# A change to a kernel

A Trainium2 kernel in raw Bass. Each change is traced through the code before it is run; then its result is given, and at the end why.

## The inputs

The reference program's inputs, by name, type and shape:

~~~text
x: float32 [2, 1024, 256]
ctx_1024: float32 [2, 77, 256]
L0_attn_Wq: float32 [256, 256]
L0_attn_bq: float32 [256]
L0_attn_Wk: float32 [256, 256]
L0_attn_bk: float32 [256]
L0_attn_Wv: float32 [256, 256]
L0_attn_bv: float32 [256]
L0_attn_q_scale: float32 [16]
L0_attn_q_bias: float32 [16]
L0_attn_k_scale: float32 [16]
L0_attn_k_bias: float32 [16]
L0_attn_v_scale: float32 [16]
L0_attn_v_bias: float32 [16]
L0_attn_Wo: float32 [256, 256]
L0_attn_bo: float32 [256]
L0_xattn_Wq: float32 [256, 256]
L0_xattn_bq: float32 [256]
L0_xattn_Wk: float32 [256, 256]
L0_xattn_bk: float32 [256]
L0_xattn_Wv: float32 [256, 256]
L0_xattn_bv: float32 [256]
L0_xattn_Wo: float32 [256, 256]
L0_xattn_bo: float32 [256]
L0_ffn_router_w: float32 [8, 256]
L0_ffn_router_b: float32 [8]
L0_ffn_expert_w: float32 [8, 256, 256]
L0_ffn_expert_b: float32 [8, 256]
L1_attn_qkv_w: float32 [256, 768]
L1_attn_qkv_b: float32 [768]
L1_attn_out_w: float32 [256, 256]
L1_attn_out_b: float32 [256]
L1_xattn_Wq: float32 [256, 256]
L1_xattn_bq: float32 [256]
L1_xattn_Wk: float32 [256, 256]
L1_xattn_bk: float32 [256]
L1_xattn_Wv: float32 [256, 256]
L1_xattn_bv: float32 [256]
L1_xattn_gamma: float32 [256]
L1_xattn_beta: float32 [256]
L1_ffn_Wr: float32 [256, 8]
L1_ffn_br: float32 [8]
L1_ffn_W1: float32 [8, 256, 1024]
L1_ffn_b1: float32 [8, 1024]
L1_ffn_W2: float32 [8, 1024, 256]
L1_ffn_b2: float32 [8, 256]
~~~

## The kernel

This version passes the check below. Parts that the changes do not touch are left out, as marked.

~~~python
from contextlib import ExitStack
import concourse.bass as bass
from concourse import mybir
F32 = mybir.dt.float32
BF16 = mybir.dt.bfloat16
I32 = mybir.dt.int32
U32 = mybir.dt.uint32
ALU = mybir.AluOpType
ACT = mybir.ActivationFunctionType
AX = mybir.AxisListType
P = 128
B, S, D = 2, 1024, 256
KD = D // P
NH, HD = 16, 16
T = B * S // P
TB = T // B
C = 77
E, F = 8, 1024
KF = F // P
BANK = 512
G = 4
NG = NH // G
NU = B * NG
SLOT = 32
# ... lines 25 to 32 left out
SCALE = HD ** -0.5
TOPK = 32
LOWEST = -3.0e38
# ... lines 36 to 42 left out
    def f32(self, n):
        a = self.at
        self.at += n
        assert self.at <= self.size, (self.at, self.size)
        return self.arena[:, a:a + n]
    def bf16(self, n):
        return self.f32((n + 1) // 2).bitcast(BF16)
def fills(causal):
    out = []
    for i in range(TB):
        keys = (i + 1) * P if causal else S
        for k in range(0, keys, BANK):
            out.append((i, k // BANK, min(BANK, keys - k)))
    return out
def build(nc, a, out):
# ... lines 58 to 64 stand in the diff
            return sems[name]
        SIZE = 53200
        arena = ctx.enter_context(nc.sbuf_tensor("arena", [P, SIZE], F32))
        PS = ctx.enter_context(nc.psum_tensor("banks", [P, 8, BANK], F32))
        R = Region(arena, SIZE)
        def scratch(name, shape, dt=F32):
            return nc.dram_tensor(name, shape, dt, kind="Internal").ap()
        parts_dram = [scratch(f"parts{l}", [2, NPART, B * D, S], BF16) for l in range(2)]
        v_dram = [scratch(f"v{l}", [NU, P, TB, G * SLOT]) for l in range(2)]
        o_dram = [scratch(f"o{l}", [B * D, S]) for l in range(2)]
# ... lines 75 to 80 left out
        hT = R.f32(KD * B * S).rearrange("p (k n) -> p k n", k=KD)
        ident = R.f32(P)
# ... lines 83 to 90 left out
        std = R.f32(T)
        rstd = R.f32(T)
# ... lines 93 to 99 stand in the diff
        b_out = [R.f32(D) for _ in range(2)]
        b_qk1 = R.f32(4)
        ln_scale = R.f32(3 * HD).rearrange("p (s d) -> p s d", s=3)
        ln_bias = R.f32(3 * HD).rearrange("p (s d) -> p s d", s=3)
        cmean = R.f32(9 * NH)
        xb_out = R.f32(D)
        gamma, beta = R.f32(D), R.f32(D)
        xq_b = [R.f32(KD) for _ in range(2)]
# ... lines 108 to 120 stand in the diff
                        ("L0_xattn_Wq", 0), ("L1_xattn_Wq", 1), ("L0_xattn_Wo", 0)]
# ... lines 122 to 128 stand in the diff
            ZW = 2048
            zero_tile = R.f32(ZW)
            tmp = R.f32(P)
            @block.sync
            def _(sp):
                def load(dst, src, name):
                    sp.dma_start(dst, src).then_inc(sem(name), 16)
                for b in range(B):
                    for t in range(0, TB, 4):
                        load(x[:, b * TB + t:b * TB + t + 4, :],
# ... lines 139 to 166 left out
                for l in range(2):
                    rows = xs_dram[l].rearrange("(p r) d -> p (r d)", p=P)
                    for n0 in range(0, NS * D, ZW):
                        w = min(ZW, NS * D - n0)
                        sp.dma_start(rows[:, n0:n0 + w], zero_tile[:, 0:w]).then_inc(sem("xs_clear"), 16)
            @block.gpsimd
            def _(pool):
                pool.memset(zero_tile, 0.0).then_inc(sem("zeroed"), 1)
                pool.memset(tmp, 0.0).then_inc(sem("const"), 1)
# ... lines 176 to 185 stand in the diff
                          allow_small_or_imprecise_dtypes=True).then_inc(sem("const"), 1)
                pool.wait_ge(sem("const"), 10)
                pool.affine_select(out=ident, in_=tmp, compare_op=ALU.not_equal, fill=1.0, base=0,
                                   pattern=[[-1, P]], channel_multiplier=1).then_inc(sem("const"), 1)
                pool.affine_select(out=hmask, in_=hmask, compare_op=ALU.is_ge, fill=0.0, base=0,
                                   pattern=[[-HD, 8]], channel_multiplier=1).then_inc(sem("const"), 1)
                pool.affine_select(out=upper, in_=onesb, compare_op=ALU.is_gt, fill=0.0, base=0,
                                   pattern=[[1, P]], channel_multiplier=-1).then_inc(sem("const"), 1)
                pool.affine_select(out=future, in_=tmp, compare_op=ALU.is_ge, fill=MASKED, base=0,
# ... lines 195 to 206 stand in the diff
            @block.vector
            def _(dve):
                dve.wait_ge(sem("w0_in"), W0_IN)
                flat = w_qkv[0].rearrange("p k (h d) -> p (k h) d", d=HD)
                dve.tensor_reduce(cmean, flat, AX.X, ALU.add).then_inc(sem("centre"), 1)
                dve.wait_ge(sem("centre"), 1)
                dve.tensor_scalar(cmean, cmean, 1.0 / HD, None, ALU.mult).then_inc(sem("centre"), 1)
                dve.wait_ge(sem("centre"), 2)
                dve.tensor_tensor(flat, flat, cmean.unsqueeze(2).to_broadcast([P, 9 * NH, HD]),
                                  ALU.subtract).then_inc(sem("centre"), 1)
            @block.tensor
            def _(pe):
                pe.wait_ge(sem("const"), CONST)
                pe.wait_ge(sem("xw_in"), XW_IN)
                for n in range(len(xw_names)):
                    if n >= 2:
                        pe.wait_ge(sem("xwT"), n - 1)
# ... lines 224 to 234 left out
                pe.wait_ge(sem("xwT"), len(xw_names))
# ... lines 236 to 256 left out
            def _(dve):
                dve.wait_ge(sem("const"), CONST)
                for n in range(len(xw_names)):
                    dve.wait_ge(sem("xwT_ps"), n + 1)
                    src = PS[:, n % 2, 0:KD * D].rearrange("p (k n) -> p k n", k=KD)
                    if n < 4:
                        dve.tensor_copy(xw_t[n], src).then_inc(sem("xwT"), 1)
# ... lines 264 to 270 stand in the diff
                for l in range(2):
                    for half in range(KD):
                        dve.wait_ge(sem("kt_ps"), n + 1)
                        if n:
                            dve.wait_ge(sem("kblk"), n * B)
                        dve.tensor_scalar(kt_raw[:, 0, :], PS[:, 3 + n % 2, 0:B * C], xk_b[l][:, half:half + 1], None,
                                          ALU.add).then_inc(sem("kt"), 1)
# ... lines 278 to 280 left out
                                              hmask.unsqueeze(2).to_broadcast([P, 8, C]), ALU.mult).then_inc(sem("kblk"), 1)
                        n += 1
                n = 0
                for l in range(2):
                    for b in range(B):
                        dve.wait_ge(sem("vx_ps"), n + 1)
                        if n:
                            dve.wait_ge(sem("xv"), n)
                        dst = xv[l][0:C, b, :, 0:HD]
                        dve.tensor_tensor(vx_raw[0:C], PS[0:C, 5 + n % 2, 0:D], xv_b[l][0:C], ALU.add).then_inc(sem("vx"), 1)
                        dve.wait_ge(sem("vx"), n + 1)
                        if l == 1:
                            dve.tensor_tensor(vx_mask[0:C], vx_raw[0:C], vx_raw[0:C], ALU.is_equal).then_inc(sem("vxm"), 1)
                            dve.wait_ge(sem("vxm"), b + 1)
                            dve.copy_predicated(dst, vx_mask[0:C].rearrange("p (h d) -> p h d", h=NH),
                                                vx_raw[0:C].rearrange("p (h d) -> p h d", h=NH)).then_inc(sem("xv"), 1)
                        else:
# ... lines 298 to 313 stand in the diff
                dve.wait_ge(sem(x_sem), x_val)
                for t in range(T):
# ... lines 316 to 320 left out
                dve.tensor_scalar(std, mv[:, :, 1], LN_EPS, None, ALU.add).then_inc(sem(s + "_var"), 1)
# ... lines 322 to 326 left out
                                      ALU.mult).then_inc(sem(s + "_h"), 1)
            @block.scalar
            def _(act):
                act.wait_ge(sem(s + "_var"), 1)
                act.activation(std, std, ACT.Sqrt).then_inc(sem(s + "_std"), 1)
                for t in range(T):
                    act.wait_ge(sem(s + "_tr"), t + 1)
                    act.copy(hT[:, :, t * P:(t + 1) * P],
                             PS[:, 6 + t % 2, 0:KD * P].rearrange("p (k n) -> p k n", k=KD)).then_inc(sem(s + "_hT"), 1)
            @block.tensor
            def _(pe):
                pe.wait_ge(sem("const"), CONST)
                for t in range(T):
                    pe.wait_ge(sem(s + "_h"), t + 1)
                    if t >= 2:
                        pe.wait_ge(sem(s + "_hT"), t - 1)
                    for k in range(KD):
                        mm = pe.transpose(PS[:, 6 + t % 2, k * P:(k + 1) * P], h[:, t, k * P:(k + 1) * P], ident)
                    mm.then_inc(sem(s + "_tr"), 1)
        def add_bias(block, s, bias, wsem, wval):
            @block.gpsimd
            def _(pool):
                pool.wait_ge(sem(s + "_h"), T)
                pool.wait_ge(sem(wsem), wval)
                pool.tensor_tensor(x, x, bias.unsqueeze(1).to_broadcast([P, T, D]), ALU.add).then_inc(sem(s + "_xb"), 1)
        def split_chunks(s, R_parts, u_bufs, source, dest):
            def act_part(act, i):
                if i < 16:
                    ps, bias, ready, val = source(i)
                    act.wait_ge(sem(ready), val)
                    if i >= 3:
# ... lines 358 to 364 stand in the diff
                    act.activation(dest(i - 1, 1), src, ACT.Identity).then_inc(sem(s + "_s2"), 1)
            def pool_part(pool, i):
                if i < 16:
                    pool.wait_ge(sem(s + "_s1"), i + 1)
                    pool.tensor_tensor(u_bufs[i % 3], u_bufs[i % 3], dest(i, 0), ALU.subtract).then_inc(sem(s + "_r1"), 1)
                if i >= 1 and i - 1 < 16:
                    pool.wait_ge(sem(s + "_s2"), i)
                    pool.wait_ge(sem(s + "_r1"), i)
                    pool.tensor_tensor(dest(i - 1, 2), u_bufs[(i - 1) % 3], dest(i - 1, 1), ALU.subtract).then_inc(sem(s + "_s3"), 1)
# ... lines 374 to 376 left out
            sp.wait_ge(sem(s + "_s1"), 8 * (b + 1))
# ... lines 378 to 383 left out
        def qkv0(block):
# ... lines 385 to 395 left out
            def dest(i, n):
                return parts[i // TB][:, n, :, (i % TB) * P:(i % TB + 1) * P]
# ... lines 398 to 414 left out
                        pe.wait_ge(sem(s + "_n"), t + 1)
                        if t >= 2:
                            pe.wait_ge(sem(s + "_s1"), t - 1)
# ... lines 418 to 442 left out
                        dve.reciprocal(ss[t % 4], ss[t % 4]).then_inc(sem(s + "_rs"), 1)
            @block.scalar
            def _(act):
                for i in range(T):
                    act.wait_ge(sem(s + "_var"), i + 1)
                    act.activation(ss[i % 4], ss[i % 4], ACT.Sqrt).then_inc(sem(s + "_std"), 1)
                    if i >= 4:
                        act_split(act, i - 4)
                for i in range(T - 4, T + 1):
                    act_split(act, i)
# ... lines 453 to 459 left out
                    pool.wait_ge(sem(s + "_rs"), t + 1)
# ... lines 461 to 466 left out
                                       ALU.add).then_inc(sem(s + "_n"), 1)
# ... lines 468 to 484 left out
            def _(sp):
                for t in range(T):
                    sp.wait_ge(sem(s + "_v"), t + 1)
                    b = t // TB
                    sp.dma_start(v_dram[0][b * NG:(b + 1) * NG, :, t % TB, :].rearrange("g p n -> p g n"),
                                 vt[t % 2].rearrange("p (g j) s -> p g (j s)", g=NG)).then_inc(sem(f"{s}_vst{t % 2}"), 16)
                    if t == TB + 5:
                        store_parts(sp, s, 0, 0, parts)
                store_parts(sp, s, 0, 1, parts)
        def qkv1(block):
# ... lines 495 to 499 left out
            def where(i):
                b, m, half = i // 8, (i % 8) // 2, i % 2
                return b, m, half
            def source(i):
                b, m, half = where(i)
                return PS[:, 4 + i % 2, :], b_qk1[:, m:m + 1], s + "_ps", i + 1
            def dest(i, n):
                b, m, half = where(i)
                return parts[b][:, n, m, half * BANK:(half + 1) * BANK]
# ... lines 509 to 511 left out
                pe.wait_ge(sem("w_in"), W_IN)
# ... lines 513 to 516 left out
                        pe.wait_ge(sem(s + "_s1"), i - 1)
# ... lines 518 to 529 left out
            def _(act):
                act.wait_ge(sem("w_in"), W_IN)
                for i in range(17):
                    act_split(act, i)
            @block.gpsimd
            def _(pool):
                pool.wait_ge(sem("e0_x"), T)
                for v in vt:
                    pool.memset(v[:, :, HD:SLOT], 1.0).then_inc(sem(s + "_vpad"), 1)
                for i in range(17):
                    pool_split(pool, i)
            @block.vector
            def _(dve):
                dve.wait_ge(sem("w_in"), W_IN)
# ... lines 544 to 553 left out
            def _(sp):
                for t in range(T):
                    sp.wait_ge(sem(s + "_v"), t + 1)
                    b = t // TB
                    sp.dma_start(v_dram[1][b * NG:(b + 1) * NG, :, t % TB, :].rearrange("g p n -> p g n"),
                                 vt[t % 2].rearrange("p (g j) s -> p g (j s)", g=NG)).then_inc(sem(f"{s}_vst{t % 2}"), 16)
                for b in range(B):
                    store_parts(sp, s, 1, b, parts)
        def attention(block, l, causal):
# ... lines 563 to 659 left out
            def pv(pe, u, r, kt):
# ... lines 661 to 664 left out
                for bank in range(2):
                    c0, c1 = max(lo, bank * BANK), (bank + 1) * BANK
# ... lines 667 to 675 left out
                pe.wait_ge(sem("const"), CONST)
# ... lines 677 to 706 left out
            def _(act):
                def unit(u):
                    for st in range(STEPS):
# ... lines 710 to 716 left out
                        act.activation(prob[st % PR][:, lo:S], score[st % 2][:, lo:S], ACT.Exp,
                                       scale=SCALE).then_inc(sem(s + "_exp"), 1)
# ... lines 719 to 722 left out
            def _(dve):
# ... lines 724 to 731 left out
                def maxima(u):
                    for f in range(NF):
                        j, i, kb, w = unit_fills[f]
# ... lines 735 to 761 left out
        def project(block, l):
            s, at, lns = f"p{l}", f"a{l}", ("ln0", "ln3")[l]
# ... lines 764 to 772 left out
                sp.dma_start(OT, o_dram[l].rearrange("(c p) t -> p c t", p=P)).then_inc(sem(s + "_ot"), 16)
# ... lines 774 to 785 left out
                dve.wait_ge(sem(s + "_ot"), 16)
# ... lines 787 to 791 left out
                    dve.wait_ge(sem(s + "_y"), t + 1)
                    dve.tensor_tensor(x[:, t, :], x[:, t, :], PS[:, t % 2, 0:D], ALU.add).then_inc(sem(s + "_x"), 1)
            @block.tensor
            def _(pe):
                for t in range(T):
# ... lines 797 to 800 left out
                    if t == 0:
                        pe.wait_ge(sem("w_in"), W_IN)
                    for k in range(KD):
                        mm = pe.matmul(PS[:, t % 2, 0:D], OT[:, b * KD + k, (t % TB) * P:(t % TB + 1) * P],
                                       w_out[l][:, k, :], start=(k == 0), stop=(k == KD - 1))
                    mm.then_inc(sem(s + "_y"), 1)
# ... lines 807 to 1002 stand in the diff
                                     z_dram[b].rearrange("h t p d -> (h t p d)").rearrange("(t p d) -> p t d", t=TB, p=P)
                                     ).then_inc(sem(f"{s}_z{b}"), 16)
                @block.vector
                def _(dve):
                    for b in range(B):
                        dve.wait_ge(sem(f"{s}_z{b}"), 16)
                        for t in range(b * TB, (b + 1) * TB):
                            dve.tensor_tensor(h[:, t, :], h[:, t, :], z[:, t, :], ALU.add).then_inc(sem(s + "_hz"), 1)
# ... lines 1011 to 1028 left out
                def _(act):
                    act.wait_ge(sem(s + "_var2"), 1)
                    act.activation(std, std, ACT.Sqrt).then_inc(sem(s + "_std2"), 1)
                @block.gpsimd
                def _(pool):
                    for t in range(T):
                        pool.wait_ge(sem(s + "_n2"), t + 1)
                        pool.tensor_tensor(h[:, t, :], h[:, t, :], gamma, ALU.mult).then_inc(sem(s + "_g2"), 1)
                        pool.wait_ge(sem(s + "_g2"), t + 1)
                        pool.tensor_tensor(h[:, t, :], h[:, t, :], beta, ALU.add).then_inc(sem(s + "_gb"), 1)
        def moe(block, l, free_sem, free_val):
            s, lns = f"e{l}", ("ln2", "ln5")[l]
# ... lines 1041 to 1140 left out
                def _(act):
                    for e in range(E):
                        act.wait_ge(sem(s + "_wep"), e + 1)
                        act.copy(WeT[:, e * KD * D:(e + 1) * KD * D], PS[:, 4 + e % 2, :]).then_inc(sem(s + "_weT"), 1)
            @block.scalar
            def _(act):
                act.wait_ge(sem(s + "_ld"), 1)
                act.activation(tb, ta, ACT.Exp).then_inc(sem(s + "_le"), 1)
# ... lines 1149 to 1221 left out
            def _(pool):
                pool.wait_ge(sem(s + "_pos"), 1)
                pool.wait_ge(sem("xs_clear"), 16 * 2 * -(-NS * D // 2048))
                pool.wait_ge(sem(lns + "_h"), T)
                for t in range(T):
                    pool.indirect_dma_start(
                        out=xs_dram[l], out_offset=bass.IndirectOffsetOnAxis(ap=posi[:, t:t + 1], axis=0),
# ... lines 1229 to 1231 left out
                for t in range(T):
                    if t >= NY:
                        pool.wait_ge(sem(s + "_x"), t - NY + 1)
# ... lines 1235 to 1243 stand in the diff
                with eng.Fori(1, NS // 2) as i:
                    body(eng, i * 2, 0, 2, i)
                    body(eng, i * 2 + 1, 1, 3, i)
                body(eng, NS - 1, 0, 2, NS // 2)
# ... lines 1248 to 1267 left out
            def _(pe):
# ... lines 1269 to 1274 left out
                def body(pe, st, r, used, n):
# ... lines 1276 to 1284 left out
                    if not big:
                        if used > 1:
                            pe.wait_ge(sem(s + "_yb"), st - 1)
                        ps = PS[:, 2 + r, 0:D]
                        for k in range(KD):
                            pe.matmul(ps, xsT[r][:, k, :], WeT[:, bass.ds(e * (KD * D) + k * D, D)], start=(k == 0), stop=False)
                        pe.matmul(ps, onesb[0:NPART, :], b1[:, bass.ds(e * D, D)], start=False, stop=True).then_inc(sem(s + "_y"), 1)
# ... lines 1292 to 1294 left out
                    for half in range(2):
                        ps = PS[:, 2 + half, :]
# ... lines 1297 to 1310 left out
                    ps = PS[:, 6, 0:D]
                    for k in range(KF):
                        pe.matmul(ps, h1T[0][:, k, :], W2[:, bass.ds(e * (KF * D) + k * D, D)], start=(k == 0), stop=False)
                    pe.matmul(ps, onesb[0:NPART, :], b2[:, bass.ds(e * D, D)], start=False, stop=True).then_inc(sem(s + "_y"), 1)
                tiles(pe, body)
            @block.scalar
            def _(act):
                def body(act, st, r, used, n):
# ... lines 1319 to 1323 left out
                    act.wait_ge(sem(s + "_y"), st + 1)
# ... lines 1325 to 1329 left out
            def _(dve):
                if big:
                    def body(dve, st, r, used, n):
                        dve.wait_ge(sem(s + "_h1tp"), st + 1)
                        dve.tensor_copy(h1T[0].rearrange("p (a k) n -> p a (k n)", a=2), PS[:, 4:6, :]).then_inc(sem(s + "_h1T"), 1)
                    tiles(dve, body)
                for t in range(T):
                    dve.wait_ge(sem(f"{s}_yg{t % NY}"), 16 * (t // NY + 1))
                    dve.scalar_tensor_tensor(out=x[:, t, :], in0=yg[t % NY], scalar=gate[:, t:t + 1], in1=x[:, t, :],
                                             op0=ALU.mult, op1=ALU.add).then_inc(sem(s + "_x"), 1)
# ... lines 1340 to 1364 left out
            def _(sp):
                for t in range(T):
                    sp.wait_ge(sem("e1_x"), t + 1)
                    sp.dma_start(out[t // TB, (t % TB) * P:(t % TB + 1) * P, :], x[:, t, :]).then_inc(sem("out"), 16)
                sp.wait_ge(sem("out"), 16 * T)
# ... lines 1370 to 1384 left out
~~~

## The check

Each version is built for the chip and then run in the instruction-level simulator with its race detector on. The run must end, and the outputs must be finite and agree with the reference within bounds. A version can fail by a data race, a semaphore race, a deadlock, NaN or inf, wrong values, a read of memory that it has not written, or a refusal by the build. The simulator fills memory that was never written with NaN and refuses most reads of bytes that still belong to an earlier tile.

## Change 1, to the kernel above

~~~diff
--- before.py
+++ after.py
@@ -58,7 +58,7 @@
     ctx = ExitStack()
     with ctx:
         sems = {}
-        KEPT = ("const", "w_in", "xw_in", "kblk", "xv", "xwo", "xs_clear", "x_in", "out", "e0_x")
+        KEPT = ("const", "w_in", "xw_in", "kblk", "xv", "xs_clear", "x_in", "out", "e0_x")
         def sem(name):
             if name not in sems:
                 sems[name] = nc.alloc_semaphore(name)
@@ -93,7 +93,6 @@
         count = R.f32(32)
         order = R.f32(E)
         hmask = R.f32(8)
-        pick = R.f32(NG * D).rearrange("p (g n) -> p g n", g=NG)
         base_mark = R.at
         w_qkv = [R.f32(3 * 3 * D).rearrange("p (k n) -> p k n", k=3) for _ in range(2)]
         w_out = [R.f32(KD * D).rearrange("p (k n) -> p k n", k=KD) for _ in range(2)]
@@ -108,13 +107,13 @@
         xk_b = [R.f32(KD) for _ in range(2)]
         xv_b = [R.f32(D) for _ in range(2)]
         xwqT = [R.f32(KD * D).rearrange("p (k n) -> p k n", k=KD) for _ in range(2)]
-        xwo = R.f32(NG * D).rearrange("p (g n) -> p g n", g=NG)
+        xwo = R.f32(KD * D).rearrange("p (k n) -> p k n", k=KD)
         ctxT = R.f32(KD * B * C).rearrange("p (k n) -> p k n", k=KD)
         kblk = [R.f32(B * KD * 8 * C).rearrange("p (b k j c) -> p b k j c", b=B, k=KD, j=8) for _ in range(2)]
         xv = [R.f32(B * NH * SLOT).rearrange("p (b h s) -> p b h s", b=B, h=NH) for _ in range(2)]
         work_mark = R.at
         W0_IN, XW_IN, W_IN = 16 * 12, 16 * (8 + 2 * 5), 16 * 13
-        CONST = 33
+        CONST = 17
         def prepare(block):
             R.at = work_mark
             xw_names = [("L0_xattn_Wk", 0), ("L0_xattn_Wv", 0), ("L1_xattn_Wk", 1), ("L1_xattn_Wv", 1),
@@ -122,7 +121,6 @@
             xw_raw = [R.f32(KD * D).rearrange("p (k n) -> p k n", k=KD) for _ in xw_names]
             xw_t = [R.f32(KD * D).rearrange("p (k n) -> p k n", k=KD) for _ in range(4)]
             ctx_raw = R.f32(B * D).rearrange("p (b d) -> p b d", b=B)
-            ctx_wo = R.f32(KD * D).rearrange("p (k n) -> p k n", k=KD)
             kt_raw = R.f32(KD * B * C).rearrange("p (k n) -> p k n", k=KD)
             vx_raw = R.f32(D)
             vx_mask = R.f32(D).bitcast(I32)
@@ -176,10 +174,9 @@
                 pool.memset(onesf, 1.0).then_inc(sem("const"), 1)
                 pool.memset(onesb, 1.0).then_inc(sem("const"), 1)
                 pool.memset(hmask, 1.0).then_inc(sem("const"), 1)
-                pool.memset(pick.rearrange("p g n -> p (g n)"), 0.0).then_inc(sem("const"), 1)
-                pool.memset(xwo.rearrange("p g n -> p (g n)"), 0.0).then_inc(sem("const"), 1)
                 for l in range(2):
-                    pool.memset(xv[l].rearrange("p b h s -> p (b h s)"), 0.0).then_inc(sem("const"), 1)
+                    pool.memset(xv[l][:, :, :, 0:HD], 0.0).then_inc(sem("const"), 1)
+                    pool.memset(xv[l][:, :, :, HD:SLOT], 1.0).then_inc(sem("const"), 1)
                 pool.iota(count, pattern=[[1, 32]], base=0, channel_multiplier=0,
                           allow_small_or_imprecise_dtypes=True).then_inc(sem("const"), 1)
                 pool.iota(order, pattern=[[-1, E]], base=E, channel_multiplier=0,
@@ -195,12 +192,7 @@
                                    pattern=[[-1, P]], channel_multiplier=1).then_inc(sem("const"), 1)
                 pool.affine_select(out=futureT, in_=tmp, compare_op=ALU.is_ge, fill=MASKED, base=0,
                                    pattern=[[1, P]], channel_multiplier=-1).then_inc(sem("const"), 1)
-                for j in range(G):
-                    for g in range(NG):
-                        blk = pick[:, g, (g * G + j) * HD:(g * G + j + 1) * HD]
-                        pool.affine_select(out=blk, in_=blk, compare_op=ALU.not_equal, fill=1.0, base=-SLOT * j,
-                                           pattern=[[-1, HD]], channel_multiplier=1).then_inc(sem("const"), 1)
-                pool.wait_ge(sem("const"), 15 + 16)
+                pool.wait_ge(sem("const"), 15)
                 pool.affine_select(out=hmask, in_=hmask, compare_op=ALU.is_ge, fill=0.0, base=HD - 1,
                                    pattern=[[HD, 8]], channel_multiplier=-1).then_inc(sem("const"), 1)
                 pool.tensor_copy(identb, ident).then_inc(sem("const"), 1)
@@ -264,7 +256,7 @@
                     elif n < 6:
                         dve.tensor_copy(xwqT[n - 4], src).then_inc(sem("xwT"), 1)
                     else:
-                        dve.tensor_copy(ctx_wo, src).then_inc(sem("xwT"), 1)
+                        dve.tensor_copy(xwo, src).then_inc(sem("xwT"), 1)
                 dve.wait_ge(sem("ctxT_ps"), 1)
                 dve.tensor_copy(ctxT, PS[:, 2, 0:KD * B * C].rearrange("p (k n) -> p k n", k=KD)).then_inc(sem("ctxT"), 1)
                 n = 0
@@ -298,16 +290,6 @@
                             dve.tensor_copy(dst, vx_raw[0:C].rearrange("p (h d) -> p h d", h=NH)).then_inc(sem("xv"), 1)
                         n += 1
                 dve.wait_ge(sem("xv"), 2 * B)
-            wo_rows = scratch("wo_rows", [D, D])
-            @block.sync
-            def _(sp):
-                sp.wait_ge(sem("xwT"), len(xw_names))
-                sp.dma_start(wo_rows.rearrange("(k p) n -> p k n", p=P), ctx_wo).then_inc(sem("wo_st"), 16)
-                sp.wait_ge(sem("wo_st"), 16)
-                sp.wait_ge(sem("const"), CONST)
-                for j in range(G):
-                    src = wo_rows.rearrange("(g j d) n -> j d g n", g=NG, j=G)
-                    sp.dma_start(xwo[SLOT * j:SLOT * j + HD], src[j]).then_inc(sem("xwo"), 16)
         def ln(block, s, x_sem, x_val, transposed=True):
             @block.vector
             def _(dve):
@@ -358,7 +340,7 @@
                         act.wait_ge(sem(s + "_s3"), i - 2)
                     kw = {} if bias is None else {"bias": bias}
                     act.activation(u_bufs[i % 3], ps, ACT.Identity, **kw).then_inc(sem(s + "_u"), 1)
-                    act.activation(dest(i, 0), ps if not isinstance(ps, tuple) else ps[0], ACT.Identity, **kw).then_inc(sem(s + "_s1"), 1)
+                    act.activation(dest(i, 0), ps, ACT.Identity, **kw).then_inc(sem(s + "_s1"), 1)
                 if i >= 1 and i - 1 < 16:
                     act.wait_ge(sem(s + "_r1"), i)
                     src = u_bufs[(i - 1) % 3]
@@ -807,196 +789,259 @@
         def cross(block, l, top):
             s, lns = f"x{l}", ("ln1", "ln4")[l]
             R.at = work_mark
-            HC = 4 * C
-            cell = R.f32(1)
+            cell = R.f32(2 * 10).rearrange("p (r n) -> p r n", r=2)
             qt = [R.f32(KD * P).rearrange("p (k n) -> p k n", k=KD) for _ in range(2)]
             sc = [R.f32(NH * C).rearrange("p (h c) -> p h c", h=NH) for _ in range(2)]
-            left = [R.f32(NH * C).rearrange("p (h c) -> p h c", h=NH) for _ in range(2)]
             ex = [R.f32(NH * C).rearrange("p (h c) -> p h c", h=NH) for _ in range(2)]
+            left = [R.f32(NH * C).rearrange("p (h c) -> p h c", h=NH) for _ in range(2)] if top else None
             m8 = [R.f32(NH * 8 * 4).rearrange("p (r h e) -> p r h e", r=4, h=NH) for _ in range(2)]
             rs = [R.f32(NH) for _ in range(2)]
             wT = [R.f32(NH * P).rearrange("p (h n) -> p h n", h=NH) for _ in range(2)]
             ot = [R.f32(NG * P).rearrange("p (g n) -> p g n", g=NG) for _ in range(2)]
-            wo = xwo if l == 0 else pick
+            cx = [R.f32(D) for _ in range(2)]
+            ct = [R.f32(KD * P).rearrange("p (k n) -> p k n", k=KD) for _ in range(2)]
             if l == 1:
                 z_dram = scratch("z", [B, NH, TB, P, HD])
-                zb = [R.f32(D) for _ in range(2)]
                 z = R.f32(T * D).rearrange("p (t d) -> p t d", t=T)
-            WITH = 1 if top else 0
+            GROUPS = ((0, 6, 0, 0), (6, 2, 1, 0), (8, 4, 1, 2 * C), (12, 4, 2, 0))
+            OUTS = ((0, 0, 2, 6 * C), (12 * C, 2, 1, 4 * C))
+            QB, WB, OB, TB7 = 3, 4, 6, 7
+            NLAG = 2 if top else 3
+            def late(v):
+                return not isinstance(v, int) or v > 0
+            def inside(t):
+                return not isinstance(t, int) or 0 <= t < T
             def each(body):
-                def run(eng, b):
-                    if b == 0:
-                        body(eng, 0, 0, 0, 0, 0)
-                        body(eng, 0, 1, 1, 1, 0)
-                        with eng.Fori(1, TB // 2) as i:
-                            body(eng, 0, i * 2, 0, 2, i)
-                            body(eng, 0, i * 2 + 1, 1, 3, i)
-                    else:
-                        with eng.Fori(TB // 2, TB) as i:
-                            body(eng, 1, i * 2, 0, 2, i)
-                            body(eng, 1, i * 2 + 1, 1, 3, i)
+                def run(eng):
+                    for t in range(-1, 4):
+                        body(eng, t, t % 2)
+                    with eng.Fori(2, 7) as i:
+                        body(eng, i * 2, 0)
+                        body(eng, i * 2 + 1, 1)
+                    for t in range(14, T + 3):
+                        body(eng, t, t % 2)
                 return run
-            def cols(t):
-                return slice(t * P, (t + 1) * P) if isinstance(t, int) else bass.ds(t * P, P)
-            def pe_front(pe, b, t, r, used):
-                if used:
-                    pe.wait_ge(sem(s + "_y"), t)
-                    if used > 0:
-                        pe.wait_ge(sem(s + "_xd"), t)
-                for half in range(KD):
-                    for k in range(KD):
-                        mm = pe.matmul(PS[:, 6, half * P:(half + 1) * P], xwqT[l][:, k, half * P:(half + 1) * P],
-                                       hT[:, k, cols(t)], start=(k == 0), stop=(k == KD - 1))
-                mm.then_inc(sem(s + "_q"), 1)
-                pe.wait_ge(sem(s + "_qt"), t * KD + KD)
-                if used:
-                    pe.wait_ge(sem(s + "_scout"), t)
-                for c in range(4):
-                    kb = kblk[l][:, b, c // 2, (c % 2) * 4:(c % 2) * 4 + 4, :]
-                    mm = pe.matmul(PS[:, c, 0:HC], qt[r][:, c // 2, :], kb.rearrange("p j c -> p (j c)"),
-                                   start=True, stop=True)
-                mm.then_inc(sem(s + "_s"), 1)
-            def pe_back(pe, b, t, r, used):
-                pe.wait_ge(sem(s + "_w"), t + 1)
-                for c in range(4):
-                    if used or c >= 2:
-                        pe.wait_ge(sem(s + "_wt"), t * 4 + c - 1)
-                    for j in range(4):
-                        mm = pe.transpose(PS[0:C, 4 + c % 2, j * P:(j + 1) * P], ex[r][:, c * 4 + j, :], ident)
-                    mm.then_inc(sem(s + "_wtp"), 1)
-                pe.wait_ge(sem(s + "_wt"), t * 4 + 4)
-                if used:
-                    pe.wait_ge(sem(s + "_ot"), t)
-                for g in range(NG):
-                    for j in range(G):
-                        mm = pe.matmul(PS[SLOT * j:SLOT * (j + 1), 7, g * P:(g + 1) * P], xv[l][0:C, b, g * G + j, :],
-                                       wT[r][0:C, g * G + j, :], start=True, stop=True)
-                mm.then_inc(sem(s + "_op"), 1)
-                pe.wait_ge(sem(s + "_ot"), t + 1)
-                for g in range(NG):
-                    mm = pe.matmul(PS[:, 6, 0:D], ot[r][:, g, :], wo[:, g, :], start=(g == 0), stop=(g == NG - 1))
-                mm.then_inc(sem(s + "_y"), 1)
             @block.tensor
             def _(pe):
                 pe.wait_ge(sem(lns + "_hT"), T)
                 pe.wait_ge(sem("kblk"), 4 * B)
                 pe.wait_ge(sem("xv"), 2 * B)
-                pe.wait_ge(sem("xwo"), 16 * G)
-                def body(eng, b, t, r, used, n):
-                    pe_front(eng, b, t, r, used)
-                    pe_back(eng, b, t, r, used)
-                run = each(body)
-                for b in range(B):
-                    run(pe, b)
+                def query(t, r):
+                    if late(t - 4) and l == 0:
+                        pe.wait_ge(sem(s + "_xd"), t - 4)
+                    if late(t):
+                        pe.wait_ge(sem(s + "_qt"), t * KD)
+                    for half in range(KD):
+                        for k in range(KD):
+                            mm = pe.matmul(PS[:, QB, half * P:(half + 1) * P], xwqT[l][:, k, half * P:(half + 1) * P],
+                                           hT[:, k, t * P:(t + 1) * P], start=(k == 0), stop=(k == KD - 1))
+                    mm.then_inc(sem(s + "_q"), 1)
+                def scores(t, r, b):
+                    pe.wait_ge(sem(s + "_qt"), t * KD + KD)
+                    if late(t):
+                        pe.wait_ge(sem(s + "_scout"), t * 2)
+                    for h0, hn, bank, col in GROUPS:
+                        kb = kblk[l][:, b, h0 // 8, h0 % 8:h0 % 8 + hn, :]
+                        mm = pe.matmul(PS[:, bank, col:col + hn * C], qt[r][:, h0 // 8, :],
+                                       kb.rearrange("p j c -> p (j c)"), start=True, stop=True)
+                    mm.then_inc(sem(s + "_s"), 1)
+                def turn_weights(t, r, c):
+                    if c == 0:
+                        pe.wait_ge(sem(s + "_w"), t + 1)
+                    if late(t * 4 + c - 1):
+                        pe.wait_ge(sem(s + "_wt"), t * 4 + c - 1)
+                    for j in range(4):
+                        mm = pe.transpose(PS[0:C, WB + c % 2, j * P:(j + 1) * P], ex[r][:, c * 4 + j, :], ident)
+                    mm.then_inc(sem(s + "_wtp"), 1)
+                def context(t, r, b):
+                    pe.wait_ge(sem(s + "_wt"), t * 4 + 4)
+                    if late(t):
+                        pe.wait_ge(sem(s + "_ot"), t)
+                    for g in range(NG):
+                        for j in range(G):
+                            mm = pe.matmul(PS[SLOT * j:SLOT * (j + 1), OB, g * P:(g + 1) * P], xv[l][0:C, b, g * G + j, :],
+                                           wT[r][0:C, g * G + j, :], start=True, stop=True)
+                    mm.then_inc(sem(s + "_op"), 1)
+                def turn_context(t, r):
+                    pe.wait_ge(sem(s + "_ot"), t + 1)
+                    if late(t):
+                        pe.wait_ge(sem(s + "_n"), t)
+                    for g in range(NG):
+                        mm = pe.transpose(PS[:, TB7, g * P:(g + 1) * P], ot[r][:, g, :], ident)
+                    mm.then_inc(sem(s + "_otp"), 1)
+                def output(t, r):
+                    pe.wait_ge(sem(s + "_n"), t + 1)
+                    if late(t):
+                        pe.wait_ge(sem(s + "_xd"), t)
+                    if late(min(t + 5, T) * KD):
+                        pe.wait_ge(sem(s + "_qt"), min(t + 5, T) * KD)
+                    for k in range(KD):
+                        mm = pe.transpose(PS[:, QB, k * P:(k + 1) * P], cx[r][:, k * P:(k + 1) * P], ident)
+                    mm.then_inc(sem(s + "_ctp"), 1)
+                    pe.wait_ge(sem(s + "_ct"), t + 1)
+                    for k in range(KD):
+                        mm = pe.matmul(PS[:, QB, D:2 * D], ct[r][:, k, :], xwo[:, k, :], start=(k == 0), stop=(k == KD - 1))
+                    mm.then_inc(sem(s + "_y"), 1)
+                for t in range(-1, T + 3):
+                    r, o = t % 2, (t + 1) % 2
+                    if inside(t + 1):
+                        query(t + 1, o)
+                    if inside(t - 1):
+                        turn_weights(t - 1, o, 0)
+                        turn_weights(t - 1, o, 1)
+                    if inside(t + 1):
+                        scores(t + 1, o, (t + 1) // TB)
+                    if inside(t - 1):
+                        turn_weights(t - 1, o, 2)
+                        turn_weights(t - 1, o, 3)
+                        context(t - 1, o, (t - 1) // TB)
+                    if inside(t - 2):
+                        turn_context(t - 2, r)
+                    if inside(t - 3) and l == 0:
+                        output(t - 3, o)
             @block.scalar
             def _(act):
-                def body(act, b, t, r, used, n):
+                def queries(t, r):
                     act.wait_ge(sem(s + "_q"), t + 1)
                     for half in range(KD):
-                        act.activation(qt[r][:, half, :], PS[:, 6, half * P:(half + 1) * P], ACT.Identity,
+                        act.activation(qt[r][:, half, :], PS[:, QB, half * P:(half + 1) * P], ACT.Identity,
                                        bias=xq_b[l][:, half:half + 1]).then_inc(sem(s + "_qt"), 1)
-                    if top:
-                        act.wait_ge(sem(s + "_s"), t + 1)
-                        if used > 1:
-                            act.wait_ge(sem(s + "_d"), t - 1)
-                            act.wait_ge(sem(s + "_topped"), (t - 1) * NH)
-                        act.copy(sc[r].rearrange("p (c j) k -> p c (j k)", c=4), PS[:, 0:4, 0:HC]).then_inc(sem(s + "_scout"), 1)
-                    act.wait_ge(sem(s + "_d"), t + 1)
-                    act.activation(ex[r], ex[r], ACT.Exp, scale=SCALE if top else 1.0).then_inc(sem(s + "_e"), 1)
-                    for c in range(4):
-                        act.wait_ge(sem(s + "_wtp"), t * 4 + c + 1)
-                        act.copy(wT[r][0:C, c * 4:c * 4 + 4, :], PS[0:C, 4 + c % 2, :].rearrange("p (j n) -> p j n", j=4)
-                                 ).then_inc(sem(s + "_wt"), 1)
-                run = each(body)
-                for b in range(B):
-                    run(act, b)
+                def copy_weights(t, r, c):
+                    act.wait_ge(sem(s + "_wtp"), t * 4 + c + 1)
+                    if late(t - 1):
+                        act.wait_ge(sem(s + "_op"), t - 1)
+                    act.copy(wT[r][0:C, c * 4:c * 4 + 4, :], PS[0:C, WB + c % 2, :].rearrange("p (j n) -> p j n", j=4)
+                             ).then_inc(sem(s + "_wt"), 1)
+                def body(act, t, r):
+                    o = 1 - r
+                    if top and inside(t - 1):
+                        act.wait_ge(sem(s + "_d2"), t)
+                        act.activation(left[o], left[o], ACT.Exp, scale=SCALE).then_inc(sem(s + "_e2"), 1)
+                    if inside(t + 1):
+                        queries(t + 1, o)
+                    if inside(t - 1):
+                        copy_weights(t - 1, o, 0)
+                        copy_weights(t - 1, o, 1)
+                    if top and inside(t + 1):
+                        act.wait_ge(sem(s + "_s"), t + 2)
+                        if late(t):
+                            act.wait_ge(sem(s + "_d"), t)
+                            act.wait_ge(sem(s + "_k0"), t * NH)
+                        for c0, bank, nb, w in OUTS:
+                            act.copy(sc[o].rearrange("p h c -> p (h c)")[:, c0:c0 + nb * w].rearrange("p (a n) -> p a n", a=nb),
+                                     PS[:, bank:bank + nb, 0:w]).then_inc(sem(s + "_scout"), 1)
+                    if inside(t - 1):
+                        copy_weights(t - 1, o, 2)
+                        copy_weights(t - 1, o, 3)
+                    if inside(t):
+                        act.wait_ge(sem(s + "_d"), t + 1)
+                        act.activation(ex[r], ex[r], ACT.Exp, scale=SCALE if top else 1.0).then_inc(sem(s + "_e"), 1)
+                    if inside(t - 1):
+                        act.wait_ge(sem(s + "_op"), t)
+                        if late(t - 2):
+                            act.wait_ge(sem(s + "_otp"), t - 2)
+                        act.copy(ot[o], PS[:, OB, :].rearrange("p (g n) -> p g n", g=NG)).then_inc(sem(s + "_ot"), 1)
+                    if l == 0 and inside(t - 3):
+                        act.wait_ge(sem(s + "_ctp"), t - 2)
+                        if late(t - 4):
+                            act.wait_ge(sem(s + "_y"), t - 4)
+                        act.copy(ct[o], PS[:, QB, 0:D].rearrange("p (k n) -> p k n", k=KD)).then_inc(sem(s + "_ct"), 1)
+                each(body)(act)
             @block.gpsimd
             def _(pool):
-                def body(pool, b, t, r, used, n):
-                    pool.wait_ge(sem(s + "_m"), (t + 1) * (NH if top else 1))
-                    if top:
-                        pool.wait_ge(sem(s + "_scout"), t + 1)
-                    if used > 1:
-                        pool.wait_ge(sem(s + "_wtp"), (t - 1) * 4)
-                    src = m8[r][:, 0, :, 0:1]
-                    pool.tensor_tensor(ex[r], sc[r], src.to_broadcast([P, NH, C]), ALU.subtract).then_inc(sem(s + "_d"), 1)
-                    if top:
-                        pool.wait_ge(sem(s + "_rs"), t + 1)
-                        pool.tensor_tensor(ex[r], ex[r], rs[r].unsqueeze(2).to_broadcast([P, NH, C]), ALU.mult).then_inc(sem(s + "_w"), 1)
-                run = each(body)
-                for b in range(B):
-                    run(pool, b)
+                def less_max(dst, src, r):
+                    return pool.tensor_tensor(dst, src, m8[r][:, 0, :, 0:1].to_broadcast([P, NH, C]), ALU.subtract)
+                def body(pool, t, r):
+                    o = 1 - r
+                    if top and inside(t - 1):
+                        pool.wait_ge(sem(s + "_topped"), t * NH)
+                        less_max(left[o], left[o], o).then_inc(sem(s + "_d2"), 1)
+                        pool.wait_ge(sem(s + "_e2"), t)
+                        pool.wait_ge(sem(s + "_e"), t)
+                        pool.tensor_tensor(ex[o], ex[o], left[o], ALU.subtract).then_inc(sem(s + "_w"), 1)
+                    if inside(t):
+                        pool.wait_ge(sem(s + "_m"), (t + 1) * (NH if top else 1))
+                        if late(t - 1):
+                            pool.wait_ge(sem(s + "_wtp"), (t - 1) * 4)
+                        less_max(ex[r], sc[r], r).then_inc(sem(s + "_d"), 1)
+                each(body)(pool)
             @block.vector
             def _(dve):
                 if l == 0:
                     dve.wait_ge(sem("ln1_xb"), 1)
-                def back(dve, t, r, used, n):
-                    dve.wait_ge(sem(s + "_op"), t + 1)
-                    dve.tensor_copy(ot[r], PS[:, 7, :].rearrange("p (g n) -> p g n", g=NG)).then_inc(sem(s + "_ot"), 1)
-                    dve.wait_ge(sem(s + "_y"), t + 1)
-                    if l == 0:
-                        row = x[:, t, :] if isinstance(t, int) else x[:, bass.ds(t, 1), :].rearrange("p a d -> p (a d)")
-                        dve.tensor_tensor(row, row, PS[:, 6, 0:D], ALU.add).then_inc(sem(s + "_xd"), 1)
-                    else:
-                        if used > 1:
-                            dve.wait_ge(sem(f"{s}_zst{r}"), 16 * n)
-                        dve.tensor_copy(zb[r], PS[:, 6, 0:D]).then_inc(sem(s + "_xd"), 1)
-                def body(dve, b, t, r, used, n):
+                else:
+                    dve.wait_ge(sem(lns + "_h"), T)
+                def largest(t, r):
                     hn = t * NH
-                    if top:
-                        dve.wait_ge(sem(s + "_scout"), t + 1)
-                        if used > 1:
-                            dve.wait_ge(sem(s + "_d"), t - 1)
-                        dve.memset(cell, 0.0)
-                        for k in range(4):
-                            if k:
-                                dve.wait_ge(sem(f"{s}_k{k - 1}"), hn + NH)
-                                dve.memset(cell, 0.0)
-                            for hd in range(NH):
-                                src = (sc if k == 0 else left)[r][:, hd, :]
-                                dve.max(m8[r][:, k, hd, :], src).then_inc(sem(s + "_m" if k == 0 else f"{s}_m{k}"), 1)
-                            dve.wait_ge(sem(s + "_m" if k == 0 else f"{s}_m{k}"), hn + NH)
-                            dve.memset(cell, 0.0)
-                            for hd in range(NH):
-                                src = (sc if k == 0 else left)[r][:, hd, :]
-                                dve.match_replace(out=left[r][:, hd, :], in_to_replace=m8[r][:, k, hd, :], in_values=src,
-                                                  imm_value=LOWEST).then_inc(sem(f"{s}_k{k}" if k < 3 else s + "_topped"), 1)
-                        dve.wait_ge(sem(s + "_topped"), hn + NH)
-                        dve.wait_ge(sem(s + "_e"), t + 1)
-                        dve.scalar_tensor_tensor(out=ex[r], in0=left[r], scalar=LOWEST, in1=ex[r], op0=ALU.is_equal,
-                                                 op1=ALU.mult).then_inc(sem(s + "_sel"), 1)
-                        dve.wait_ge(sem(s + "_sel"), t + 1)
-                    else:
-                        dve.wait_ge(sem(s + "_s"), t + 1)
-                        if used > 1:
-                            dve.wait_ge(sem(s + "_d"), t - 1)
-                        dve.tensor_scalar(sc[r].rearrange("p (c j) k -> p c (j k)", c=4), PS[:, 0:4, 0:HC], -3.4028234e38, None,
-                                          ALU.max).then_inc(sem(s + "_scout"), 1)
-                        dve.wait_ge(sem(s + "_scout"), t + 1)
-                        dve.tensor_reduce(m8[r][:, 0, :, 0], sc[r], AX.X, ALU.max).then_inc(sem(s + "_m"), 1)
-                        dve.wait_ge(sem(s + "_e"), t + 1)
-                    dve.tensor_reduce(rs[r], ex[r], AX.X, ALU.add).then_inc(sem(s + "_sum"), 1)
+                    dve.wait_ge(sem(s + "_scout"), t * 2 + 2)
+                    dve.memset(cell[:, r, 8:9], 0.0)
+                    if late(t - 1):
+                        dve.wait_ge(sem(s + "_w"), t - 1)
+                        dve.memset(cell[:, r, 9:10], 0.0)
+                    for k in range(4):
+                        if k:
+                            dve.wait_ge(sem(f"{s}_k{k - 1}"), hn + NH)
+                            dve.memset(cell[:, r, 2 * k:2 * k + 1], 0.0)
+                        for hd in range(NH):
+                            src = (sc if k == 0 else left)[r][:, hd, :]
+                            dve.max(m8[r][:, k, hd, :], src).then_inc(sem(s + "_m" if k == 0 else f"{s}_m{k}"), 1)
+                        dve.wait_ge(sem(s + "_m" if k == 0 else f"{s}_m{k}"), hn + NH)
+                        dve.memset(cell[:, r, 2 * k + 1:2 * k + 2], 0.0)
+                        for hd in range(NH):
+                            src = (sc if k == 0 else left)[r][:, hd, :]
+                            dve.match_replace(out=left[r][:, hd, :], in_to_replace=m8[r][:, k, hd, :], in_values=src,
+                                              imm_value=LOWEST).then_inc(sem(f"{s}_k{k}" if k < 3 else s + "_topped"), 1)
+                def maxima(t, r):
+                    dve.wait_ge(sem(s + "_s"), t + 1)
+                    if late(t - 1):
+                        dve.wait_ge(sem(s + "_d"), t - 1)
+                    for c0, bank, nb, w in OUTS:
+                        dve.tensor_scalar(sc[r].rearrange("p h c -> p (h c)")[:, c0:c0 + nb * w].rearrange("p (a n) -> p a n", a=nb),
+                                          PS[:, bank:bank + nb, 0:w], -3.4028234e38, None, ALU.max).then_inc(sem(s + "_scout"), 1)
+                    dve.wait_ge(sem(s + "_scout"), t * 2 + 2)
+                    dve.tensor_reduce(m8[r][:, 0, :, 0], sc[r], AX.X, ALU.max).then_inc(sem(s + "_m"), 1)
+                def normalize(t, r):
+                    o = PS[:, TB7, :].rearrange("p (h s) -> p h s", h=NH)
+                    dve.wait_ge(sem(s + "_otp"), t + 1)
+                    dve.tensor_scalar(rs[r], o[:, :, HD], 1e-30, None, ALU.max).then_inc(sem(s + "_sum"), 1)
                     dve.wait_ge(sem(s + "_sum"), t + 1)
                     dve.reciprocal(rs[r], rs[r]).then_inc(sem(s + "_rs"), 1)
-                    if not top:
-                        dve.wait_ge(sem(s + "_rs"), t + 1)
-                        dve.tensor_tensor(ex[r], ex[r], rs[r].unsqueeze(2).to_broadcast([P, NH, C]), ALU.mult).then_inc(sem(s + "_nrm"), 1)
-                        dve.wait_ge(sem(s + "_nrm"), t + 1)
+                    dve.wait_ge(sem(s + "_rs"), t + 1)
+                    if late(t - 1):
+                        if l == 0:
+                            dve.wait_ge(sem(s + "_ctp"), t - 1)
+                        else:
+                            dve.wait_ge(sem(f"{s}_zst{r}"), (t - r) * 8)
+                    dve.tensor_tensor(cx[r].rearrange("p (h d) -> p h d", h=NH), o[:, :, 0:HD],
+                                      rs[r].unsqueeze(2).to_broadcast([P, NH, HD]), ALU.mult).then_inc(sem(s + "_n"), 1)
+                def body(dve, t, r):
+                    o = 1 - r
+                    if inside(t):
+                        if top:
+                            largest(t, r)
+                        else:
+                            maxima(t, r)
+                    if inside(t - NLAG):
+                        normalize(t - NLAG, r if NLAG == 2 else o)
+                    if not top and inside(t):
+                        dve.wait_ge(sem(s + "_e"), t + 1)
                         dve.tensor_scalar(ex[r], ex[r], 0.0, None, ALU.max).then_inc(sem(s + "_w"), 1)
-                    back(dve, t, r, used, t // 2 if isinstance(t, int) else n)
-                run = each(body)
-                for b in range(B):
-                    run(dve, b)
+                    if l == 0 and inside(t - 3):
+                        dve.wait_ge(sem(s + "_y"), t - 2)
+                        row = x[:, t - 3, :] if isinstance(t, int) else x[:, bass.ds(t - 3, 1), :].rearrange("p a d -> p (a d)")
+                        dve.tensor_tensor(row, row, PS[:, QB, D:2 * D], ALU.add).then_inc(sem(s + "_xd"), 1)
+                each(body)(dve)
             if l == 1:
                 @block.sync
                 def _(sp):
-                    def body(sp, b, t, r, used, n):
-                        sp.wait_ge(sem(s + "_xd"), t + 1)
+                    def store(t, r):
+                        sp.wait_ge(sem(s + "_n"), t + 1)
                         sp.dma_start(z_dram[b].rearrange("h t p d -> t p h d")[t - b * TB],
-                                     zb[r].rearrange("p (h d) -> p h d", h=NH)).then_inc(sem(f"{s}_zst{r}"), 16)
-                    run = each(body)
+                                     cx[r].rearrange("p (h d) -> p h d", h=NH)).then_inc(sem(f"{s}_zst{r}"), 16)
                     for b in range(B):
-                        run(sp, b)
+                        with sp.Fori(b * TB // 2, (b + 1) * TB // 2) as i:
+                            store(i * 2, 0)
+                            store(i * 2 + 1, 1)
                         for r in range(2):
                             sp.wait_ge(sem(f"{s}_zst{r}"), 16 * (b + 1) * TB // 2)
                         sp.dma_start(z[:, b * TB:(b + 1) * TB, :],
@@ -1235,9 +1280,6 @@
                     pool.indirect_dma_start(
                         out=yg[t % NY], out_offset=None, in_=ys_dram[l],
                         in_offset=bass.IndirectOffsetOnAxis(ap=posi[:, t:t + 1], axis=0)).then_inc(sem(f"{s}_yg{t % NY}"), 16)
-            @block.vector
-            def _(dve):
-                pass
             def tiles(eng, body):
                 body(eng, 0, 0, 0, 0)
                 body(eng, 1, 1, 1, 0)
~~~

### Trace

1. Hunks in order.
 - `KEPT` loses "xwo".
 - `pick` is deleted (1024 words per partition).
 - `xwo` shrinks from NG*D=1024 to KD*D=512 words, and `CONST` goes from 33 to 17.
 - `ctx_wo` is deleted.
 - The pool memsets of `pick` and `xwo` go; each `xv[l]` gets two memsets (0:HD zero, HD:SLOT one).
 - Sixteen `affine_select` go, and the wait becomes 15.
 - DVE copies transposed Wo straight into `xwo`; the SP round trip through `wo_rows` goes.
 - `split_chunks` drops a tuple test.
 - `cross` is rewritten as a pipeline over banks 0-2 (scores), 3 (query, ct, y), 4-5 (weights), 6 (context), 7 (turned context).
 - An empty vector body in `moe` goes.

2. Constants. Removed: two memsets and 16 selects. Added: two memsets (four for `xv` against two). 33-18+2=17, matching `CONST`. The earlier `wait_ge(sem("const"), 10)` sees -2+2=0 change. 31 becomes 15. All agree.

3. Does `xwo` have a writer before its reader? DVE writes it at n=6 with `xwT`; PE in prepare waits `xwT` for `len(xw_names)` before going on, and later `kblk` and `xv` increments follow it. `cross` waits `kblk` and `xv`. The layout is natural rows (k p), and `ct` holds cx columns (h d) turned by 128-row halves, so `ct[r][:, k, :]` against `xwo[:, k, :]` contracts matching rows. Only l == 0 reads it. For l == 1 the old `pick` was a selector, so storing `cx` directly gives the same order.

4. Score layout. GROUPS: heads 0-5 use bank 0, 462 columns; heads 6-7 bank 1 at 0-153; heads 8-11 bank 1 at 154-461; heads 12-15 bank 2, 308. Each fits 512. `kblk` slices are 0:6, 6:8, 0:4, 4:8 with `h0 // 8` = 0,0,1,1. OUTS reads two banks of 462 (924 = 12*77), then 308. The second start in bank 1 clears the written bits of heads 6-7 too, but the Trainium skill's PSUM page says only bits are cleared, not data, and nothing accumulates there afterwards.

5. Denominator. Context matmuls use `xv[0:C, b, h, :]` of 32 columns, 16 of them ones, so partition 32j+16 of `ot` is the weight sum. Turned, column h*32+16 is `o[:, :, HD]`. All 128 partitions are written by four j tiles. NaN weights in the non-top branch are zeroed by `max 0.0` before the sum; an all-zero row meets 1e-30. Each DVE operation takes one PSUM tensor.

6. Top selection: `ex - left`. Does an unselected key cancel? Both are exp(SCALE*(score - max)) of the same fp32 inputs, so the difference is zero. A selected key has left at LOWEST, whose exp is zero. Four rounds of eight give 32.

7. Bank 3, the most shared bank. PE iteration t runs query(t+1), then output(t-3). Query(5), at t=4, waits `xd` >= 1, so y of output(0), issued at t=3, was read. Output(0) waits `qt` >= 5*2, so queries 0-4 are out of columns 0:256 before transposes overwrite them. The y matmul waits `ct`, so ACT's read precedes it. At t=13, query(14) waits xd>=10, with outputs 0-9 issued. At t=18, output(15) waits `qt` >= 32 and `xd` >= 15. No reader overlaps a PE write, and ACT's query read comes after `xd`.

8. Other banks. `turn_weights` index 4t+c waits `wt` >= 4t+c-1, which covers index two back. Context waits `ot` >= t; `turn_context` waits `n` >= t, after both DVE reads of bank 7; scores wait `scout` >= 2t with two increments per token.

9. SBUF reuse for token t.
 - `sc` (top): writing token t+1 waits `d` >= t and `k0` >= t*NH, freeing t-1. Non-top waits `d` >= t-1.
 - `left` and `m8` (top): `w` >= t-1, which follows the pool reads of t-2.
 - `ex`: `wtp` >= (t-1)*4.
 - `wT`: `op` >= t-1.
 - `ot`: writing t-1 waits `otp` >= t-2. `ct`: `y` >= t-4 for t-3.
 - `cx`: `ctp` >= t-1, or `zst` >= (t-r)*8; t=2,r=0 gives 16, t=3,r=1 gives 16, t=15,r=1 gives 112 = seven stores.
 - `rs`: normalize(t) waits `otp` >= t+1, whose PE step waited `n` >= t, so t-2 has been read.
 - `qt`: q(t) follows scores(t-2) on PE, whose matmuls complete in order.
 Same-engine reads after writes carry waits: `sum`, `rs`, `scout`, `m`, `k`.

10. Loop cover. Bodies run -1..3, Fori(2,7) gives 4..13, then 14..18. Symbolic `inside` is true: at t=4, t-3=1; at t=13, t+1=14, all in range. Symbolic `late` is true: the smallest case, t-4=0, waits for 0, harmless. Parity: t-2 uses r, t-3 uses o.

11. Is there a wait cycle? Top, t=0: PE query(1), scores(1) need `qt` 4 and `scout` 2, from ACT body 0's queries and body -1's copies. ACT then waits `d` >= 1, needing pool body 0, which needs DVE largest(0) and scout 2, already given. At t=1: ACT first waits `d2`, pool gives it after DVE's topped 16; exp gives `e2`; pool subtracts after `e`=1 from body 0 and gives `w`=1; PE turns weights 0,1; ACT copies them; scores(2), needing `qt` 6, are issued; ACT takes scores; weights 2,3; then exp, for which pool has given `d`. Context, then `ot`. At t=3 output(0) needs `n` 1 from DVE body 2, whose `otp` 1 came from PE t=2. `ct` is last in ACT body 3; no ACT wait there needs a later PE step.

12. Non-top: DVE body t waits `e` >= t+1 last; normalize(t-3) needs `otp` from PE iteration t-1, which needs `w` from DVE body t-2. No cycle. With l == 1, SP stores after `n`, and its loops cover 0..7 and 8..15; it waits 64 and 128 before each reload.

13. For l == 1, `y` and `xd` are no longer incremented. Visible users after `cross` wait `z{b}`. The `free_sem` arguments to `moe` are in lines left out; since `z` lies in the same work region, releasing it on `xd` would already have been too early, but this stays unseen.

14. Space. Base falls by 1536 words. Per `cross`, cx and ct add 1024 and cell 19; zb's 512 goes for l == 1, and `left` goes when not top. The total falls. The tuple test was idle, since the line before it passes `ps` to activation whole. The empty vector body issued nothing.

15. Weighing: no race, cycle or layout error follows from the printed lines. The riskiest new access is PE's overwrite of bank 3 columns 0:256 by the cx transposes beside queries, closed by `pe.wait_ge(sem(s + "_qt"), min(t + 5, T) * KD)` and the `xd` wait in `query`. The remaining doubt is an unseen wait on `x1_xd` or `x1_y`. The forecast is that it passes.

Verdict before the run: it passes the check (chance of passing: 80 in 100).

### Result

The version passed the check.

## Why change 1 passed

A near version failed with a data race:

~~~text
PsumBankConflict: PSUM bank conflict (core 0): PE WRITE(banks) and the earlier DVE READ(banks) both use PSUM bank 3, partitions 0-31, and nothing orders them: the earlier instruction is DVE instruction #2878 and engine PE is only synchronized with DVE instructions through #2877.
Prior Instruction I-7550 : DVE TensorTensor wait:S[x0_y]>=12 out=[dt.float32@arena_set+2816:[[53200, 128], [1, 256]]] in=[dt.float32@arena_set+2816:[[53200, 128], [1, 256]], dt.float32@banks_set+1792:[[4096, 128], [1, 256]]] op=AluOpType.add  update:S[x0_xd]++1
[cut]
~~~

From that version to this one:

~~~diff
--- before.py
+++ after.py
@@ -872,4 +872,6 @@
                 def output(t, r):
                     pe.wait_ge(sem(s + "_n"), t + 1)
+                    if late(t):
+                        pe.wait_ge(sem(s + "_xd"), t)
                     if late(min(t + 5, T) * KD):
                         pe.wait_ge(sem(s + "_qt"), min(t + 5, T) * KD)
~~~

Bank 3 is the tightest place: the query, the transposed `cx` and the `y` result share it, and DVE reads `PS[:, QB, D:2 * D]` while PE moves to the next output. The keeper is `pe.wait_ge(sem(s + "_xd"), t)` in `output`, exactly the pair of lines that the near version lacks.

While queries are still issued, another line covers this. In PE iteration t, `query(t + 1)` waits `xd` >= t-3, just what `output(t - 3)` needs. The last query, token 15 at t=14, waits `xd` >= 11. At t=15 no query remains, and `output(12)` needs `xd` >= 12.

The message fits. The DVE add waits `x0_y` >= 12 and touches x at 2816 = 11*256, so it reads token 11's result and brings `x0_xd` to 12. The PE write is likely `output(12)`'s first transpose; the message does not name it. Its wait `n` >= 13 orders PE only behind the normalize of token 12, which, if layer 0 is the top branch, stands directly before that add in DVE body 14: likely #2877 before #2878.

Transpose columns 0:256 and read columns 256:512 differ, but the rule is per bank and quadrant. The Trainium skill's PSUM page states it, and the message agrees.

On a chip. No chip run of this version is shown, and a pass in the simulator leaves that open.

The trace in hindsight. The forecast was right. Step 7 decided it: it takes bank 3 through to "output(15) waits `qt` >= 32 and `xd` >= 15", which includes the wait that the near version lacks. Step 15, however, credits the `xd` wait in `query`, which ends at 11 with token 15; the wait in `output` alone protects outputs 12 to 15, and step 7, though it names output(15), does not say that the wait in `query` has ended by then. Recounted and standing: `CONST` 33-18+2=17, 924=12*77, 112=7*16, space -1536+1024+19. Step 13 rested on left-out lines; the pass settles its doubt about a wait on `x1_xd` or `x1_y` that nothing raises, since the run ended.

To carry over. When a software pipeline shares one PSUM bank between stages, check the drain iterations separately: a wait carried by an early stage stops when that stage stops, so unless something else already orders it behind the bank's last reader, the late stage needs its own wait that covers that reader.
